# A change to a kernel

A Trainium2 kernel in raw Bass. Each change is traced through the code before it is run; then its result is given, and at the end why.

## The inputs

From the reference program:

~~~python
kernel_name = 'mk_early_fusion_d2_tok_img1024_r4_2ac64b'
~~~

The reference program's inputs, by name, type and shape:

~~~text
x: float32 [32, 3, 224, 224]
txt: float32 [32, 128, 256]
L0_tok_W1: float32 [768, 256]
L0_tok_b1: float32 [256]
L0_tok_W2: float32 [256, 256]
L0_tok_b2: float32 [256]
L0_attn_ema_delta: float32 [256, 16, 1]
L0_attn_ema_alpha: float32 [256, 16, 1]
L0_attn_ema_beta: float32 [256, 16, 1]
L0_attn_ema_gamma: float32 [256, 16]
L0_attn_ema_omega: float32 [256]
L0_attn_ln_w: float32 [256]
L0_attn_ln_b: float32 [256]
L0_attn_Wv: float32 [512, 256]
L0_attn_bv: float32 [512]
L0_attn_Wmx: float32 [1152, 256]
L0_attn_bmx: float32 [1152]
L0_attn_Wh: float32 [256, 512]
L0_attn_bh: float32 [256]
L0_attn_qk_gamma: float32 [2, 128]
L0_attn_qk_beta: float32 [2, 128]
L0_attn_rot_alpha: float32 [1, 128]
L0_attn_rot_beta: float32 [1, 128]
L0_ffn_router_w: float32 [256, 8]
L0_ffn_w1: float32 [8, 256, 256]
L0_ffn_w2: float32 [8, 256, 256]
L0_ffn_shared_gate_up: float32 [256, 512]
L0_ffn_shared_down: float32 [256, 256]
L0_ffn_shared_gate_w: float32 [256, 1]
L1_attn_w_in: float32 [1336, 256]
L1_attn_w_out: float32 [256, 512]
L1_attn_dt_bias: float32 [8]
L1_attn_D: float32 [8]
L1_ffn_theta: float32 [256, 256]
L1_ffn_phi: float32 [256, 256]
L1_ffn_theta_noise: float32 [256, 256]
L1_ffn_phi_noise: float32 [256, 256]
~~~

## The kernel

This version passes the check below. Parts that the changes do not touch are left out, as marked.

~~~python
from contextlib import ExitStack
import numpy as np
# ... lines 3 to 8 stand in the diff
P = 128
IMGS, TOKS, D = 32, 324, 256
PATCHES, TEXT = 196, 128
KC = 768 // P
DC = D // P
HALF = PATCHES // 2
NSTATE = 16
# ... lines 16 to 18 left out
class Stage:
# ... lines 20 to 26 left out
    def sb(self, name, shape, dt=F32):
        return self.ctx.enter_context(self.nc.sbuf_tensor(f"{self.tag}_{name}", shape, dt))
    def ps(self, name, shape):
        return self.ctx.enter_context(self.nc.psum_tensor(f"{self.tag}_{name}", shape, F32))
    def sem(self, name):
        return self.ctx.enter_context(self.nc.semaphore(f"{self.tag}_{name}"))
    def block(self):
        return self.ctx.enter_context(self.nc.Block())
def taps_stage(nc, T, kpad):
    with Stage(nc, "taps") as s:
        par = s.sb("par", [P, 4, DC, NSTATE])
        om = s.sb("om", [P, DC, 1])
        sg = s.sb("sg", [P, 2, DC, NSTATE])
# ... lines 40 to 46 left out
        def _(sp):
# ... lines 48 to 56 left out
        def _(act):
            act.wait_ge(loaded, 80)
            act.activation(sg[:], par[:, 0:2], ACT.Tanh, scale=0.5).then_inc(tanhs, 1)
        @block.vector
        def _(dve):
# ... lines 62 to 85 left out
def embed_stage(nc, T, h0, xn_t):
    with Stage(nc, "emb") as s:
        w1 = s.sb("w1", [P, KC, D])
        w2 = s.sb("w2", [P, DC, D])
# ... lines 90 to 95 left out
        ht = s.sb("ht", [P, 3, D])
        st, mv = s.sb("st", [P, 3, 6]), s.sb("mv", [P, 3, 2])
# ... lines 98 to 100 left out
        ln = s.sb("ln", [P, 6, 3])
        xn = s.sb("xn", [P, 3, D])
# ... lines 103 to 106 left out
        (weights, patches_in, text_in, hid_done, hid_silu, emb_done, ht_ready, init, stats, aggr, rstd, pool_step,
         normed, tr_done, xnt_ready, h0_out, xnt_out) = [s.sem(n) for n in (
# ... lines 109 to 115 left out
        def _(sp):
            for dst, src in ((w1[:], T["tok_W1"].rearrange("(k p) n -> p k n", p=P)),
# ... lines 118 to 123 left out
                sp.dma_start(dst, src).then_inc(weights, 16)
            sp.wait_ge(init, 4)
            with sp.Fori(0, IMGS) as i:
# ... lines 127 to 130 left out
                sp.dma_start(ht[:, 2, :], T["txt"][i]).then_inc(text_in, 16)
# ... lines 132 to 134 left out
        def _(pe):
# ... lines 136 to 152 left out
            def turn(n):
                pe.wait_ge(normed, 3 * n)
                pe.wait_ge(xnt_ready, 2 * n - 2)
# ... lines 156 to 170 left out
        def _(act):
            act.sem_inc(hid_silu, 2)
            act.sem_inc(xnt_ready, 2)
# ... lines 174 to 176 left out
            def silu(i):
                act.wait_ge(hid_done, i + 2)
                act.wait_ge(emb_done, i + 1)
                for f in range(DC):
                    act.activation(g[:, f, :], hid[:, f, :], ACT.Silu, bias=b1[:, f:f + 1]).then_inc(hid_silu, 1)
            def store_rows(i):
                act.wait_ge(ht_ready, i + 2)
                act.wait_ge(text_in, 16 * i + 16)
                act.dma_start(h0[i, 0:PATCHES, :].rearrange("(j p) d -> p j d", j=2),
                              ht[0:HALF, 0:2, :]).then_inc(h0_out, 16)
                act.dma_start(h0[i, PATCHES:TOKS, :], ht[:, 2, :]).then_inc(h0_out, 16)
            def affine(n):
                act.wait_ge(tr_done, n)
                act.wait_ge(xnt_out, 16 * n - 16)
                for c in range(DC):
                    act.activation(xnt[:, c, :], tr[c][:, 0:TOKS], ACT.Identity, bias=lnb[:, c:c + 1],
                                   scale=lnw[:, c:c + 1]).then_inc(xnt_ready, 1)
                act.wait_ge(xnt_ready, 2 * n)
# ... lines 195 to 205 left out
        def _(dve):
            dve.memset(ht[:], 0.0).then_inc(init, 1)
            dve.memset(neg[:], -0.5).then_inc(init, 1)
            dve.memset(eps[:], EPS).then_inc(init, 1)
            dve.sem_inc(init, 1)
# ... lines 211 to 213 left out
            dve.wait_ge(init, 4)
            with dve.Fori(0, IMGS) as i:
# ... lines 216 to 222 left out
                for j in range(3):
                    dve.bn_stats(st[:, j, :], ht[:, j, :]).then_inc(stats, 1)
# ... lines 225 to 227 left out
                for j in range(3):
                    dve.bn_aggr(mv[:, j, :], st[:, j, :]).then_inc(aggr, 1)
                dve.wait_ge(rstd, i + 2)
                dve.wait_ge(tr_done, i + 1)
                for j in range(3):
                    dve.tensor_scalar(xn[:, j, :], ht[:, j, :], mv[:, j, 0:1], ln[:, 5, j:j + 1],
                                      ALU.subtract, ALU.mult).then_inc(normed, 1)
        @block.gpsimd
        def _(pool):
# ... lines 237 to 240 left out
            pool.wait_ge(init, 4)
            with pool.Fori(0, IMGS) as i:
                pool.wait_ge(aggr, 3 * i + 3)
                pool.wait_ge(normed, 3 * i + 3)
                norm_chain(pool, mv, neg, eps, ln, pool_step, 6 * i).then_inc(rstd, 1)
def norm_chain(pool, mv, neg, eps, ln, step, base):
    var = mv[:, :, 1]
    pool.tensor_tensor(ln[:, 0, :], var, eps[:], ALU.add).then_inc(step, 1)
    pool.wait_ge(step, base + 1)
    pool.tensor_tensor(ln[:, 1, :], ln[:, 0, :], neg[:], ALU.pow).then_inc(step, 1)
    pool.wait_ge(step, base + 2)
    pool.tensor_tensor(ln[:, 2, :], ln[:, 1, :], ln[:, 1, :], ALU.mult).then_inc(step, 1)
    pool.wait_ge(step, base + 3)
    pool.tensor_tensor(ln[:, 3, :], ln[:, 2, :], var, ALU.mult).then_inc(step, 1)
    pool.wait_ge(step, base + 4)
    pool.tensor_tensor(ln[:, 3, :], ln[:, 3, :], eps[:], ALU.add).then_inc(step, 1)
    pool.wait_ge(step, base + 5)
    pool.tensor_tensor(ln[:, 4, :], ln[:, 3, :], neg[:], ALU.pow).then_inc(step, 1)
    pool.wait_ge(step, base + 6)
    return pool.tensor_tensor(ln[:, 5, :], ln[:, 4, :], ln[:, 1, :], ALU.mult)
def ema_stage(nc, T, kpad, xn_t, mx):
    QD = 4
    GQ = GROUPS // QD
    with Stage(nc, "ema") as s:
# ... lines 265 to 274 left out
        def _(sp):
# ... lines 276 to 286 left out
        def _(pool):
            pool.memset(toep[:], 0.0).then_inc(cleared, 1)
        @block.scalar
        def _(act):
# ... lines 291 to 295 left out
            for n, (dh, bc, k) in enumerate(work):
# ... lines 297 to 300 left out
                act.activation(o[:, t % 2].rearrange("p t (k d) -> p k d t", k=8)[:, k],
                               banks[n % 4][0:TC].rearrange("p g (j t) -> p (g j) t", j=4), ACT.Silu).then_inc(silu_done, 1)
        @block.tensor
        def _(pe):
            pe.wait_ge(toep_in, 64)
            for n, (dh, bc, k) in enumerate(work):
# ... lines 307 to 319 left out
EXPERTS = 8
MU, SIGMA = 0.707107, 0.282095
ERF_SCALE = 1.0 / (SIGMA * 2.0 ** 0.5)
COLS = 12
GRP = TOKS // COLS
N = COLS * IMGS
class Chain:
    def __init__(self, eng, sem, base):
        self.eng, self.sem, self.at = eng, sem, base
# ... lines 329 to 332 left out
def mix_stage(nc, T, h0, mx, h2):
    with Stage(nc, "mix") as s:
# ... lines 335 to 342 left out
        rot = s.sb("rot", [P, 4])
        trig = s.sb("trig", [P, 2, IMGS])
# ... lines 345 to 354 stand in the diff
        ebase = s.sb("ebase", [P, 3 * EXPERTS])
        ht, mt = s.sb("ht", [P, 3, D]), s.sb("mt", [P, 3, D])
        st, mv, ln = s.sb("st", [P, 3, 6]), s.sb("mv", [P, 3, 2]), s.sb("ln", [P, 6, 3])
        x1, xn, hx = s.sb("x1", [P, 3, D]), s.sb("xn", [P, 3, D]), s.sb("hx", [P, 3, D])
        mxt, xnt = s.sb("mxt", [P, DC, N]), s.sb("xnt", [P, DC, N])
        zt, rt = s.sb("zt", [P, N]), s.sb("rt", [P, 4, N])
        qt, kt = s.sb("qt", [P, N]), s.sb("kt", [P, N])
# ... lines 362 to 364 left out
        hrt = s.sb("hrt", [P, 4, N])
# ... lines 366 to 369 left out
        xft = s.sb("xft", [P, DC, N])
        lg = s.sb("lg", [P, 3, EXPERTS + 1])
        rs = s.sb("rs", [P, 3, 3])
        ex = s.sb("ex", [P, 2, 3, EXPERTS])
        pr = s.sb("pr", [P, 3, EXPERTS])
        cmp = s.sb("cmp", [P, 2, 3, EXPERTS * EXPERTS])
# ... lines 376 to 383 stand in the diff
        down = s.ps("down", [P, 2, 512])
        names = ("weights init rot_step bias_done ht_in mt_in stats aggr rstd pool_step x1_ready xn_ready hx_ready "
# ... lines 386 to 398 stand in the diff
                 (wv[:], T["wv"].rearrange("(c p) n -> p c n", p=P)),
                 (wzr[:], T["wzr"].rearrange("(c p) n -> p c n", p=P)),
                 (wuh[:], T["wuh"].rearrange("(c p) n -> p c n", p=P)),
# ... lines 402 to 418 stand in the diff
                    sp.dma_start(ht[IMGS * b:IMGS * (b + 1)],
                                 h0.rearrange("t (g j b) d -> g b t j d", j=3, b=4)[n, b]
# ... lines 421 to 424 left out
            sp.wait_ge(h2_out, 64 * GRP + 64)
        @block.tensor
        def _(pe):
            pe.wait_ge(weights, LOADED)
            def turn_in(n):
                pe.wait_ge(mt_in, 16 * n + 16)
                pe.wait_ge(xft_ready, 2 * n + 2)
                pe.wait_ge(hr_ready, 3 * n + 3)
                pe.wait_ge(route_step, NROUTE * n + 1)
                for c in range(DC):
                    for j in range(3):
                        mm = pe.transpose(bank[c][:, j * P:(j + 1) * P], mt[:, j, c * P:(c + 1) * P], ident[:])
                mm.then_inc(mt_turned, 1)
                pe.wait_ge(xn_ready, 3 * n + 3)
                pe.wait_ge(pre_ready, 3 * n + 3)
                for c in range(DC):
                    for j in range(3):
                        mm = pe.transpose(bank[2 + c][:, j * P:(j + 1) * P], xn[:, j, c * P:(c + 1) * P], ident[:])
                mm.then_inc(xn_turned, 1)
            def z_r(n, q):
                if q == 0:
                    pe.wait_ge(mxt_ready, 2 * n + 4)
                if q == 2:
                    pe.wait_ge(xnt_ready, 2 * n + 4)
                if q == 4:
                    pe.wait_ge(zr_silu, 5 * n + 1)
                for c in range(DC):
                    mm = pe.matmul(bank[q % 4][:, 0:N], wzr[:, c, q * P:(q + 1) * P], mxt[:, c, :],
                                   start=c == 0, stop=c == DC - 1)
                mm.then_inc(zr_done, 1)
            def scores(n):
                pe.wait_ge(qk_ready, 2 * n + 4)
                pe.wait_ge(zr_silu, 5 * n + 2)
                for j in range(3):
                    for b in range(4):
                        o = j * P + b * IMGS
                        mm = pe.matmul(bank[1][b * IMGS:(b + 1) * IMGS, j * IMGS:(j + 1) * IMGS],
                                       kt[:, o:o + IMGS], qt[:, o:o + IMGS], start=True, stop=True)
                mm.then_inc(sc_done, 1)
            def values(n):
                pe.wait_ge(zr_silu, 5 * n + 5)
                for j, k in enumerate((0, 2, 3)):
                    for c in range(DC):
                        mm = pe.matmul(bank[k][:, :], xnt[:, c, j * P:(j + 1) * P], wv[:, c, :],
                                       start=c == 0, stop=c == DC - 1)
                    mm.then_inc(v_done, 1)
            def attend(n):
                pe.wait_ge(at_ready, 4 * n + 4)
                pe.wait_ge(v_ready, 3 * n + 6)
                for j, k in enumerate((1, 0, 2)):
                    for f in range(4):
                        mm = pe.matmul(bank[k][:, f * P:(f + 1) * P], v[:, j, f * P:(f + 1) * P], at[:, j, :],
                                       start=True, stop=True)
                    mm.then_inc(av_done, 1)
            def update(n):
                for j, k in enumerate((3, 1, 0)):
                    pe.wait_ge(hr_ready, 3 * n + 6)
                    for c in range(DC):
                        pe.matmul(bank[k][:, :], mxt[:, c, j * P:(j + 1) * P], wuh[:, c, :], start=c == 0, stop=False,
                                  skip_group_check=True)
                    for f in range(4):
                        mm = pe.matmul(bank[k][:, D:], hrt[:, f, j * P:(j + 1) * P], wh[:, f, :],
                                       start=False, stop=f == 3, skip_group_check=True)
                    mm.then_inc(uh_done, 1)
            def turn_out(n):
                pe.wait_ge(xf_ready, 3 * n + 3)
                pe.wait_ge(pre_ready, 3 * n + 6)
                for c, k in enumerate((0, 2)):
# ... lines 493 to 495 left out
            def router(n):
                pe.wait_ge(xft_ready, 2 * n + 4)
                for j in range(3):
                    for c in range(DC):
                        mm = pe.matmul(bank[1][:, 16 * j:16 * j + EXPERTS + 1], xft[:, c, j * P:(j + 1) * P],
                                       wr[:, c, :], start=c == 0, stop=c == DC - 1)
                mm.then_inc(rt_done, 1)
# ... lines 503 to 528 stand in the diff
                for q in range(5):
                    z_r(n, q)
                scores(n)
                values(n)
                attend(n)
# ... lines 534 to 558 stand in the diff
            pe.matmul(bank[0][:, 0:IMGS], rotb[:, :, :].rearrange("p a b -> p (a b)"), rotated[:, 0, :],
                      start=True, stop=True).then_inc(bias_done, 1)
            pe.wait_ge(init, INIT)
            attention(0)
            router(0)
            with pe.Fori(0, GRP - 1) as m:
                body(m, m + 1)
# ... lines 566 to 571 stand in the diff
                act.wait_ge(mt_turned, n + 2)
                act.wait_ge(uh_done, 3 * n + 3)
                for c in range(DC):
                    act.activation(mxt[:, c, :], bank[c][:, 0:N], ACT.Copy).then_inc(mxt_ready, 1)
                act.wait_ge(xn_turned, n + 2)
                act.wait_ge(v_done, 3 * n + 3)
                for c in range(DC):
                    act.activation(xnt[:, c, :], bank[2 + c][:, 0:N], ACT.Identity, bias=lnb[:, c:c + 1],
                                   scale=lnw[:, c:c + 1]).then_inc(xnt_ready, 1)
            def evac_zr(n, q):
# ... lines 582 to 584 left out
                if q == 1:
                    act.wait_ge(hr_ready, 3 * n + 3)
                act.activation(zt[:] if q == 0 else rt[:, q - 1, :], bank[q % 4][:, 0:N], ACT.Silu,
                               bias=bzr[:, q:q + 1]).then_inc(zr_silu, 1)
            def silu_v(n):
                act.wait_ge(av_done, 3 * n + 3)
                for j in range(3):
                    act.wait_ge(vb_ready, 3 * n + j + 1)
                    act.activation(v[:, j, :], v[:, j, :], ACT.Silu).then_inc(v_ready, 1)
            def act_uh(n):
                for j in range(3):
                    act.wait_ge(pre_ready, 3 * n + j + 4)
                    act.activation(uh[:, j, 0:D], uh[:, j, 0:D], ACT.Tanh, scale=0.5).then_inc(uh_act, 1)
                    act.activation(uh[:, j, D:], uh[:, j, D:], ACT.Silu).then_inc(uh_act, 1)
            def evac_out(n):
# ... lines 600 to 605 stand in the diff
                act.activation(gate[:], lg[:, :, EXPERTS:], ACT.Tanh,
# ... lines 607 to 615 stand in the diff
                    act.dma_start(h2.rearrange("t (g j b) d -> g b t j d", j=3, b=4)[m, b],
                                  acc[IMGS * b:IMGS * (b + 1)]).then_inc(h2_out, 16)
            def attention(n):
                evac_in(n)
                for q in range(5):
                    evac_zr(n, q)
                silu_v(n)
                act_uh(n)
                evac_out(n)
# ... lines 625 to 645 stand in the diff
            attention(0)
            with act.Fori(0, GRP - 1) as m:
                body(m, m + 1)
            for e in range(9):
                silu_e(GRP - 1, e)
            store(GRP - 1)
# ... lines 652 to 661 stand in the diff
            pool.memset(eps[:], EPS).then_inc(init, 1)
            pool.memset(ebase[:], float(np.float32(np.e))).then_inc(init, 1)
            pool.memset(at[:], 0.0).then_inc(init, 1)
            pool.sem_inc(init, 1)
            pool.wait_ge(init, INIT)
            def rsqrt1(n):
                pool.wait_ge(aggr, 3 * n + 3)
                pool.wait_ge(hx_ready, n + 1)
# ... lines 670 to 678 stand in the diff
                pool.tensor_tensor(ln2[:, 1, :], ln2[:, 0, :], neg[:], ALU.pow).then_inc(rstd2, 1)
            def exps(n):
                pool.wait_ge(route_step, NROUTE * n + 4)
                pool.tensor_tensor(ex[:, 1].rearrange("p j e -> p (j e)"), ebase[:],
# ... lines 683 to 695 stand in the diff
            one(dve.scalar_tensor_tensor(rotated[:, 0, :], trig[:, 0, :], rot[:, 0:1], rotated[:, 1, :],
                                         ALU.mult, ALU.add))
            one(dve.tensor_scalar(rotated[:, 1, :], trig[:, 1, :], rot[:, 3:4], None, ALU.mult))
            one(dve.scalar_tensor_tensor(rotated[:, 2, :], trig[:, 0, :], rot[:, 2:3], rotated[:, 1, :],
                                         ALU.mult, ALU.add))
            one(dve.tensor_copy(rotb[:], rotated[:, 2:3, :].broadcast_to([P, 4, IMGS])))
            one(dve.tensor_tensor(buh[:, D:], buh[:, D:], bh[:], ALU.add))
            dve.wait_ge(bias_done, 1)
            dve.tensor_scalar(biasc[:, 0, :], bank[0][:, 0:IMGS], ERF_SCALE, -MU * ERF_SCALE,
# ... lines 705 to 711 stand in the diff
                dve.wait_ge(rstd, n + 1)
                dve.wait_ge(stats, 3 * n + 3)
# ... lines 714 to 728 stand in the diff
                dve.wait_ge(zr_silu, 5 * n + 1)
                dve.wait_ge(sc_done, n + 1)
                dve.tensor_scalar(qt[:], zt[:], qk[:, 0:1], qk[:, 2:3], ALU.mult, ALU.add).then_inc(qk_ready, 1)
                dve.tensor_scalar(kt[:], zt[:], qk[:, 1:2], qk[:, 3:4], ALU.mult, ALU.add).then_inc(qk_ready, 1)
            def erf(n):
# ... lines 734 to 751 left out
                dve.wait_ge(av_done, 3 * n + 3)
# ... lines 753 to 757 left out
            def bias_v(n):
                dve.wait_ge(av_done, 3 * n + 3)
                for j, k in enumerate((0, 2, 3)):
                    dve.wait_ge(v_done, 3 * n + j + 4)
                    dve.tensor_tensor(v[:, j, :], bank[k][:, :], bv[:], ALU.add).then_inc(vb_ready, 1)
            def times_r(n):
                dve.wait_ge(uh_done, 3 * n + 3)
                for j, k in enumerate((1, 0, 2)):
                    dve.wait_ge(av_done, 3 * n + j + 4)
                    dve.tensor_tensor(hrt[:, :, j * P:(j + 1) * P], bank[k][:, :].rearrange("p (f l) -> p f l", f=4),
                                      rt[:, :, j * P:(j + 1) * P], ALU.mult).then_inc(hr_ready, 1)
            def bias_uh(n):
                dve.wait_ge(h1_ready, n + 1)
                for j, k in enumerate((3, 1, 0)):
                    dve.wait_ge(uh_done, 3 * n + j + 4)
                    dve.tensor_tensor(uh[:, j, :], bank[k][:, :], buh[:], ALU.add).then_inc(pre_ready, 1)
            def combine(n):
                dve.wait_ge(uh_act, 6 * n + 12)
                dve.wait_ge(sum_done, 27 * n + 3)
                u, c = uh[:, :, 0:D], uh[:, :, D:]
                step = Chain(dve, comb_step, 2 * n)
# ... lines 779 to 785 stand in the diff
                dve.wait_ge(stats2, 3 * n + 3)
# ... lines 787 to 792 stand in the diff
                    dve.tensor_scalar(xf[:, j, :], h1[:, j, :], mv2[:, j, 0:1], ln2[:, 1, j:j + 1],
                                      ALU.subtract, ALU.mult).then_inc(xf_ready, 1)
            def route(n):
                dve.wait_ge(rt_done, n + 1)
                step = Chain(dve, route_step, NROUTE * n + 1)
                E3 = [P, 3, EXPERTS]
                dve.wait_ge(gate_tanh, n + 1)
                step(dve.tensor_copy(lg[:], bank[1][:, 0:48].rearrange("p (j x) -> p j x", j=3)[:, :, 0:EXPERTS + 1]))
                step(dve.tensor_reduce(rs[:, 0, :], lg[:, :, 0:EXPERTS], AX.X, ALU.max))
                step(dve.tensor_tensor(ex[:, 0], lg[:, :, 0:EXPERTS], rs[:, 0, :].unsqueeze(2).broadcast_to(E3), ALU.subtract))
                dve.wait_ge(exp_done, n + 2)
# ... lines 804 to 806 left out
                EE = [P, 3, EXPERTS, EXPERTS]
                other = pr[:].unsqueeze(2).broadcast_to(EE)
                own = pr[:].unsqueeze(3).broadcast_to(EE)
                gt, eq = (cmp[:, k].rearrange("p j (a b) -> p j a b", a=EXPERTS) for k in range(2))
                dve.tensor_tensor(gt, other, own, ALU.is_gt)
                step(dve.tensor_tensor(eq, other, own, ALU.is_equal))
                step(dve.tensor_tensor(cmp[:, 1], cmp[:, 1], lower[:].broadcast_to([P, 3, EXPERTS * EXPERTS]), ALU.mult))
                step(dve.tensor_tensor(cmp[:, 0], cmp[:, 0], cmp[:, 1], ALU.add))
                step(dve.tensor_reduce(rank[:], gt, AX.X, ALU.add))
                dve.wait_ge(sum_done, 27 * n + 27)
                step(dve.scalar_tensor_tensor(comb[:, :, 0:EXPERTS], rank[:], 1.5, pr[:], ALU.is_lt, ALU.mult))
# ... lines 818 to 824 stand in the diff
                else:
                    dve.wait_ge(sum_done, 27 * m + 3 * e + 27)
                for j in range(3):
                    dve.scalar_tensor_tensor(acc[:, j, :], down[:, j // 2, (j % 2) * D:(j % 2 + 1) * D],
                                             comb[:, j, e:e + 1], (h1 if e == 0 else acc)[:, j, :],
                                             ALU.mult, ALU.add).then_inc(sum_done, 1)
# ... lines 831 to 870 stand in the diff
HEADS, HD, R = 8, 64, 32
INNER = HEADS * HD
# ... lines 873 to 876 left out
SPAN = sum(WIDTHS)
TURN = 6.283185
ROUND = 1.5 * 2.0 ** 23
PREP = "tA0 tA1 gates ang x0 x1 x2 dd Csh Bsh d0 d1 d2 d3 lt Ga Gb C B z0 z1 z2".split()
AHEAD = ((2,), (3,), (4, 5), (6,), (7,), (), (), (), ())
TAIL = "og0 og1 og2 og3 wo0 wo1 wo2 xe0 xe1 re0 re1 re2".split()
# ... lines 883 to 885 left out
        self.sem, self.per = stage.sem(name), per
# ... lines 887 to 889 left out
    def before(self, n, k=None):
# ... lines 891 to 900 left out
def scan_stage(nc, T, h2, lam_d, out):
    with Stage(nc, "scan") as s:
# ... lines 903 to 915 left out
        ht, res = s.sb("ht", [TC, 3, D]), s.sb("res", [TC, 3, D])
        st, mv, ln = s.sb("st", [TC, 3, 6]), s.sb("mv", [TC, 3, 2]), s.sb("ln", [TC, 2, 3])
        xn, xnt = s.sb("xn", [TC, 3, D]), s.sb("xnt", [P, DC, TOKS])
# ... lines 919 to 958 left out
        weights, init, ffs = s.sem("weights"), s.sem("init"), s.sem("ffs")
        block = s.block()
        INIT = 7
# ... lines 962 to 965 left out
        def before(eng, name, n, k=None):
# ... lines 967 to 971 left out
        def was_read(eng, ring, n, name):
            _, _, read, k = ring.at(name)
            eng.wait_ge(read.sem, read.now(n, k))
        def read_before(eng, ring, n, name):
            _, _, read, k = ring.at(name)
            eng.wait_ge(read.sem, read.before(n, k))
        def used_before(eng, ring, n, name):
            _, full, _, k = ring.at(name)
# ... lines 980 to 1002 left out
        def _(sp):
            for dst, src in loads:
                sp.dma_start(dst, src).then_inc(weights, 16)
            def load(n):
                before(sp, "xn_ready", n)
                sp.dma_start(ht[:], h2[n].rearrange("(j p) d -> p j d", p=TC)).then_inc(S["ht_in"].sem, 16)
# ... lines 1009 to 1027 left out
            def body(n, i, t, f):
                if t is not None:
                    load_res(t)
                if n is not None:
                    load(n)
                if f is not None:
                    store(f)
                if n is not None:
                    shift(n)
                    spread(n)
            sp.wait_ge(init, INIT)
# ... lines 1039 to 1041 left out
        def _(pe):
            pe.wait_ge(weights, LOADED)
            pe.wait_ge(init, INIT)
            pe.wait_ge(ffs, 5)
            def fill(ring, n, name, matmuls, after=()):
                bank, full, read, k = ring.at(name)
                latest = {read: k - 1}
                for piece in after:
                    _, _, other, m = ring.at(piece)
# ... lines 1051 to 1108 left out
            def scores(i, h):
                if h == 0:
                    was_read(pe, prep, i, "C")
                    was_read(pe, prep, i, "B")
                wait(pe, "a_done", 8 * i + 8 + h)
                r = slice(64 * (h % 2), 64 * (h % 2) + 64)
                for j in range(3):
                    o = 0 if j < 2 else WIDTHS[1]
                    mm = pe.matmul(rot[0:TC, min(j, 1), o:o + WIDTHS[j]], kr[r, h // 2, j * TC:(j + 1) * TC],
                                   qr[r, h // 2, j * TC:], start=True, stop=True)
                mm.then_inc(S["rot_done"].sem, 1)
# ... lines 1120 to 1158 left out
            def body(n, i, t, f):
# ... lines 1160 to 1219 left out
        def _(act):
            act.wait_ge(ffs, 4)
            act.activation(ff[:, 0], ff[:, 2], ACT.Sin, scale=TURN).then_inc(ffs, 1)
            act.wait_ge(init, INIT)
            def copy_turned(n, c):
                bank, read = filled(act, prep, n, f"tA{c}")
                act.activation(xnt[:, c, :], bank[:, 0:TOKS], ACT.Copy).then_inc(read, 1)
# ... lines 1227 to 1241 left out
            def copy_x(n, j):
# ... lines 1243 to 1247 left out
                act.activation(x[:, j, :], bank[0:TC, :], ACT.Copy).then_inc(read, 1)
            def copy_shared(n, name, dst):
                bank, read = filled(act, prep, n, name)
                act.activation(dst[:], bank[0:NSH, 0:TOKS], ACT.Copy).then_inc(read, 1)
            def copy_g(n, name, o, w):
                bank, read = filled(act, prep, n, name)
                before(act, "a_done", n)
                act.activation(gsh[:, o:o + w], bank[0:TC, 0:w], ACT.Copy).then_inc(read, 1)
# ... lines 1256 to 1261 left out
            def silu_z(n, j):
                before(act, "og_ready", n, j + 1)
                bank, read = filled(act, prep, n, f"z{j}")
                act.activation(zs[:, j, :], bank[0:TC, :], ACT.Silu).then_inc(read, 1)
# ... lines 1266 to 1274 left out
            def copy_tail(t, name, dst):
                bank, read = filled(act, tail, t, name)
                act.activation(dst, bank[:, 0:TOKS], ACT.Copy).then_inc(read, 1)
# ... lines 1278 to 1285 left out
            def body(n, i, t, f):
# ... lines 1287 to 1337 left out
        def _(pool):
            for sig in Signal.every:
                pool.sem_inc(sig.sem, sig.per)
            pool.memset(neg[:], -0.5).then_inc(init, 1)
            pool.memset(eps[:], EPS).then_inc(init, 1)
            pool.memset(ones[:], 1.0).then_inc(init, 1)
            pool.memset(xs[:], 0.0).then_inc(init, 1)
            pool.sem_inc(init, 1)
            pool.wait_ge(init, INIT)
# ... lines 1347 to 1373 left out
            def body(n, i, t, f):
                if n is not None:
                    rsqrt(n, "aggr", "xn_ready", mv, ln, "rs_step", "rstd")
                if t is not None:
                    rsqrt(t, "aggr2", "xe_ready", mv2, ln2, "rs_step2", "rstd2")
                if n is not None:
                    beta_x(n)
                    gamma_x(n)
                    d_x(n)
            run(pool, body)
        @block.vector
        def _(dve):
# ... lines 1386 to 1392 left out
            dve.sem_inc(init, 2)
            dve.wait_ge(init, INIT)
            def stats_of(n, src, st_, mv_, stats, aggr, rstd):
                before(dve, rstd, n)
                for j in range(3):
                    dve.bn_stats(st_[:, j, :], src[:, j, :]).then_inc(S[stats].sem, 1)
# ... lines 1399 to 1402 left out
            def norm(n, src, dst, mv_, ln_, rstd, ready):
                now(dve, rstd, n)
                for j in range(3):
                    dve.tensor_scalar(dst[:, j, :], src[:, j, :], mv_[:, j, 0:1], ln_[:, 1, j:j + 1],
                                      ALU.subtract, ALU.mult).then_inc(S[ready].sem, 1)
            def gates(n):
                before(dve, "al_exp", n)
                before(dve, "gate_tanh", n)
                bank, _ = filled(dve, prep, n, "gates")
                step = Chain(dve, S["g_step"].sem, NG * n + NG)
                gv = bank[0:TC, 0:72].rearrange("p (j g) -> p j g", g=24)
                _, _, read, _ = prep.at("gates")
# ... lines 1415 to 1419 left out
            def softplus(n):
                a, _, w, b, r, s_, s2, p = (gx[:, k] for k in range(8))
# ... lines 1422 to 1453 left out
            def angle(n, q):
# ... lines 1455 to 1459 left out
                bank, _ = filled(dve, prep, n, f"d{q}")
# ... lines 1461 to 1465 left out
            def reduce_angles(n):
                now(dve, "turns", n)
                dve.tensor_scalar(th[:, 1], th[:, 0], ROUND, ROUND, ALU.add, ALU.subtract).then_inc(S["r_step"].sem, 1)
                now(dve, "r_step", n)
                dve.tensor_tensor(th[:, 2], th[:, 0], th[:, 1], ALU.subtract).then_inc(S["angles"].sem, 1)
            def copy_lam(n):
                bank, _ = filled(dve, prep, n, "lt")
# ... lines 1473 to 1520 left out
            def residual(t, j):
# ... lines 1522 to 1524 left out
                bank, _ = filled(dve, tail, t, f"wo{j}")
# ... lines 1526 to 1536 left out
            def body(n, i, t, f):
# ... lines 1538 to 1610 left out
    T = {"patches": x.transpose(0, 2, 1, 3).reshape(IMGS, P, KC * PATCHES), "txt": a["txt"],
         "tok_W1": a["L0_tok_W1"], "tok_b1": cols(a["L0_tok_b1"]), "tok_W2": a["L0_tok_W2"], "tok_b2": a["L0_tok_b2"],
         "delta": a["L0_attn_ema_delta"][:, :, 0], "alpha": a["L0_attn_ema_alpha"][:, :, 0],
         "beta": a["L0_attn_ema_beta"][:, :, 0], "gamma": a["L0_attn_ema_gamma"], "omega": cols(a["L0_attn_ema_omega"]),
         "ln_w": cols(a["L0_attn_ln_w"]), "ln_b": cols(a["L0_attn_ln_b"]), "ident": np.eye(P, dtype=np.float32)}
# ... lines 1616 to 1655 left out
    T = {k: nc.dram_tensor(f"in_{k}", v.shape, mybir.dt.from_np(v.dtype), kind="ExternalInput").ap()
         for k, v in arrays.items()}
# ... lines 1658 to 1661 left out
~~~

## The check

Each version is built for the chip and then run in the instruction-level simulator with its race detector on. The run must end, and the outputs must be finite and agree with the reference within bounds. A version can fail by a data race, a semaphore race, a deadlock, NaN or inf, wrong values, a read of memory that it has not written, or a refusal by the build. The simulator fills memory that was never written with NaN and refuses most reads of bytes that still belong to an earlier tile.

## Change 1, to the kernel above

~~~diff
--- before.py
+++ after.py
@@ -3,6 +3,7 @@
 import concourse.bass as bass
 from concourse import mybir
 F32 = mybir.dt.float32
+F32R = mybir.dt.float32r
 ALU = mybir.AluOpType
 ACT = mybir.ActivationFunctionType
 AX = mybir.AxisListType
@@ -345,10 +346,9 @@
         rotated = s.sb("rotated", [P, 3, IMGS])
         rotb = s.sb("rotb", [P, 4, IMGS])
         biasc = s.sb("biasc", [P, 1, IMGS])
-        w1 = s.sb("w1", [P, EXPERTS, DC, D])
-        w2 = s.sb("w2", [P, EXPERTS, DC, D])
-        wgu = s.sb("wgu", [P, DC, 2 * D])
-        wsd = s.sb("wsd", [P, DC, D])
+        w1 = s.sb("w1", [P, 2, EXPERTS + 2, DC, D], F32R)
+        w2 = s.sb("w2", [P, 2, EXPERTS + 1, DC, D], F32R)
+        raw = s.sb("raw", [P, 2, 2, DC, D])
         wr = s.sb("wr", [P, DC, EXPERTS + 1])
         lower = s.sb("lower", [P, 1, EXPERTS * EXPERTS])
         neg, eps, hold = s.sb("neg", [P, 3]), s.sb("eps", [P, 3]), s.sb("hold", [P, 1])
@@ -376,8 +376,10 @@
         rank = s.sb("rank", [P, 3, EXPERTS])
         gate = s.sb("gate", [P, 3, 1])
         comb = s.sb("comb", [P, 3, EXPERTS + 1])
+        xfr = s.sb("xfr", [P, 2, DC, N], F32R)
         he = s.sb("he", [P, DC, N])
-        sg, hs = s.sb("sg", [P, DC, N]), s.sb("hs", [P, DC, N])
+        her = s.sb("her", [P, 2, 2, DC, N], F32R)
+        sg = s.sb("sg", [P, DC, N])
         acc = s.sb("acc", [P, 3, D])
         bank = [s.ps(f"bank{k}", [P, 512]) for k in range(4)]
         up = s.ps("up", [P, DC, 512])
@@ -386,13 +388,14 @@
                  "mt_turned xn_turned mxt_ready xnt_ready zr_done zr_silu qk_ready sc_done erf_step at_ready v_done "
                  "vb_ready v_ready av_done hr_ready uh_done pre_ready uh_act comb_step h1_ready stats2 aggr2 rstd2 "
                  "pool_step2 xf_ready xft_done xft_ready rt_done gate_tanh route_step exp_done comb_ready up_done "
-                 "eh_silu sh_mult down_done sum_done h2_out").split()
+                 "eh_silu sh_mult down_done sum_done h2_out raw_high raw_used xft_high xft_low he_high he_low sh_high").split()
         (weights, init, rot_step, bias_done, ht_in, mt_in, stats, aggr, rstd, pool_step, x1_ready, xn_ready, hx_ready,
          mt_turned, xn_turned, mxt_ready, xnt_ready, zr_done, zr_silu, qk_ready, sc_done, erf_step, at_ready, v_done,
          vb_ready, v_ready, av_done, hr_ready, uh_done, pre_ready, uh_act, comb_step, h1_ready, stats2, aggr2, rstd2,
          pool_step2, xf_ready, xft_done, xft_ready, rt_done, gate_tanh, route_step, exp_done, comb_ready, up_done,
-         eh_silu, sh_mult, down_done, sum_done, h2_out) = [s.sem(x) for x in names]
+         eh_silu, sh_mult, down_done, sum_done, h2_out, raw_high, raw_used, xft_high, xft_low, he_high, he_low, sh_high) = [s.sem(x) for x in names]
         block = s.block()
+        raw_in = [s.sem(f"raw_in{k}") for k in range(2)]
         NERF, NROUTE = 16, 11
         INIT = 7
         loads = [(ident[:], T["ident"]), (lnw[:], T["ln_w"]), (lnb[:], T["ln_b"]),
@@ -402,17 +405,23 @@
                  (wh[:], T["wh"].rearrange("(c p) n -> p c n", p=P)),
                  (bv[:], T["bv"].broadcast_to([P, 512])), (buh[:], T["buh"].broadcast_to([P, 512])),
                  (bh[:], T["bh"].broadcast_to([P, D])), (bzr[:], T["bzr"]), (qk[:], T["qk"]), (rot[:], T["rot"]),
-                 (trig[:], T["trig"]), (w1[:], T["w1"].rearrange("e (c p) n -> p e c n", p=P)),
-                 (w2[:], T["w2"].rearrange("e (c p) n -> p e c n", p=P)),
-                 (wgu[:], T["wgu"].rearrange("(c p) n -> p c n", p=P)),
-                 (wsd[:], T["wsd"].rearrange("(c p) n -> p c n", p=P)),
+                 (trig[:], T["trig"]),
                  (wr[:], T["wr"].rearrange("(c p) n -> p c n", p=P)),
                  (lower[:, 0, :], T["lower"].broadcast_to([P, EXPERTS * EXPERTS]))]
         LOADED = 16 * len(loads)
+        pairs = [(w, e, 2, T[name][e:e + 2].rearrange("e (c p) n -> p e c n", p=P))
+                 for w, name in ((w1, "w1"), (w2, "w2")) for e in range(0, EXPERTS, 2)]
+        pairs += [(w1, EXPERTS, 2, T["wgu"].rearrange("(c p) (e n) -> p e c n", p=P, e=2)),
+                  (w2, EXPERTS, 1, T["wsd"].rearrange("(c p) (e n) -> p e c n", p=P, e=1))]
+        PARTS = ((1, 0), (0, 1), (0, 0))
         @block.sync
         def _(sp):
             for dst, src in loads:
                 sp.dma_start(dst, src).then_inc(weights, 16)
+            for k, (_, _, count, src) in enumerate(pairs):
+                if k >= 2:
+                    sp.wait_ge(raw_used, k - 1)
+                sp.dma_start(raw[:, k % 2, 0:count], src).then_inc(raw_in[k % 2], 16)
             with sp.Fori(0, GRP) as n:
                 sp.wait_ge(hx_ready, n + 1)
                 for b in range(4):
@@ -503,26 +512,24 @@
             def up_proj(m, e):
                 if e == 0:
                     pe.wait_ge(sh_mult, m + 1)
-                    pe.wait_ge(xft_ready, 2 * m + 4)
+                    pe.wait_ge(xft_low, m + 2)
                 else:
                     pe.wait_ge(eh_silu, 9 * m + e)
                 for f in range(DC):
                     for c in range(DC):
-                        w = w1[:, e, c, f * P:(f + 1) * P] if e < EXPERTS else \
-                            wgu[:, c, (e - EXPERTS) * D + f * P:(e - EXPERTS) * D + (f + 1) * P]
-                        mm = pe.matmul(up[:, f, 0:N], w, xft[:, c, :], start=c == 0, stop=c == DC - 1)
+                        for a, b in PARTS:
+                            mm = pe.matmul(up[:, f, 0:N], w1[:, a, e, c, f * P:(f + 1) * P], xfr[:, b, c, :],
+                                           start=(a, c) == (1, 0), stop=(a, b, c) == (0, 0, DC - 1))
                 mm.then_inc(up_done, 1)
             def down_proj(m, e):
-                if e < EXPERTS:
-                    pe.wait_ge(eh_silu, 9 * m + e + 1)
-                else:
-                    pe.wait_ge(sh_mult, m + 2)
+                pe.wait_ge(he_low, 9 * m + e + 2)
                 pe.wait_ge(sum_done, 27 * m + 3 * e + 27)
-                src, w = (he, w2[:, e]) if e < EXPERTS else (hs, wsd)
                 for j in range(3):
                     for f in range(DC):
-                        mm = pe.matmul(down[:, j // 2, (j % 2) * D:(j % 2 + 1) * D], src[:, f, j * P:(j + 1) * P],
-                                       w[:, f, :], start=f == 0, stop=f == DC - 1)
+                        for a, b in PARTS:
+                            mm = pe.matmul(down[:, j // 2, (j % 2) * D:(j % 2 + 1) * D],
+                                           her[:, e % 2, b, f, j * P:(j + 1) * P], w2[:, a, e, f, :],
+                                           start=(a, f) == (1, 0), stop=(a, b, f) == (0, 0, DC - 1))
                 mm.then_inc(down_done, 1)
             def attention(n):
                 turn_in(n)
@@ -534,25 +541,21 @@
                 update(n)
                 turn_out(n)
             def body(m, n):
-                def both(e, *between):
-                    up_proj(m, e)
-                    if n is not None:
-                        for f in between:
-                            f()
+                between = {}
+                if n is not None:
+                    between = {0: (lambda: turn_in(n),), 1: (lambda: z_r(n, 0), lambda: z_r(n, 1), lambda: z_r(n, 2)),
+                               2: (lambda: z_r(n, 3), lambda: z_r(n, 4), lambda: scores(n)), 3: (lambda: values(n),),
+                               4: (lambda: attend(n),), 5: (lambda: update(n),)}
+                up_proj(m, 0)
+                for e in range(EXPERTS):
+                    for part in between.get(e, ()):
+                        part()
+                    up_proj(m, e + 1)
                     down_proj(m, e)
-                both(0)
-                both(1, lambda: turn_in(n))
-                both(2, lambda: z_r(n, 0), lambda: z_r(n, 1), lambda: z_r(n, 2))
-                both(3, lambda: z_r(n, 3), lambda: z_r(n, 4), lambda: scores(n))
-                both(4, lambda: values(n))
-                both(5, lambda: attend(n))
-                both(6, lambda: update(n))
-                both(7)
-                up_proj(m, 8)
-                up_proj(m, 9)
+                up_proj(m, EXPERTS + 1)
                 if n is not None:
                     turn_out(n)
-                down_proj(m, 8)
+                down_proj(m, EXPERTS)
                 if n is not None:
                     router(n)
             pe.wait_ge(rot_step, 6)
@@ -566,6 +569,9 @@
             body(GRP - 1, None)
         @block.scalar
         def _(act):
+            for k, (w, e, count, _) in enumerate(pairs):
+                act.wait_ge(raw_in[k % 2], 16 * (k // 2) + 16)
+                act.activation(w[:, 0, e:e + count], raw[:, k % 2, 0:count], ACT.Copy).then_inc(raw_high, 1)
             act.wait_ge(weights, LOADED)
             act.wait_ge(init, INIT)
             def evac_in(n):
@@ -600,6 +606,8 @@
                 act.wait_ge(xft_done, n + 2)
                 for c, k in enumerate((0, 2)):
                     act.activation(xft[:, c, :], bank[k][:, 0:N], ACT.Copy).then_inc(xft_ready, 1)
+                act.wait_ge(xft_ready, 2 * n + 4)
+                act.activation(xfr[:, 0], xft[:], ACT.Copy).then_inc(xft_high, 1)
             def tanh_gate(n):
                 act.wait_ge(route_step, NROUTE * n + 2)
                 act.wait_ge(comb_ready, n + 1)
@@ -607,9 +615,15 @@
                                scale=0.5).then_inc(gate_tanh, 1)
             def silu_e(m, e):
                 act.wait_ge(up_done, 10 * m + e + 1)
-                if e < EXPERTS:
-                    act.wait_ge(down_done, 9 * m + e + 1)
-                act.activation((he if e < EXPERTS else sg)[:], up[:, :, 0:N], ACT.Silu).then_inc(eh_silu, 1)
+                if e == EXPERTS:
+                    act.wait_ge(sh_mult, m + 1)
+                    act.activation(sg[:], up[:, :, 0:N], ACT.Silu).then_inc(eh_silu, 1)
+                    return
+                act.wait_ge(he_low, 9 * m + e + 1)
+                act.activation(he[:], up[:, :, 0:N], ACT.Silu).then_inc(eh_silu, 1)
+                act.wait_ge(eh_silu, 9 * m + e + 1)
+                act.wait_ge(down_done, 9 * m + (2, 1)[e] if e < 2 else 9 * m + e + 1)
+                act.activation(her[:, e % 2, 0], he[:], ACT.Copy).then_inc(he_high, 1)
             def store(m):
                 act.wait_ge(sum_done, 27 * m + 54)
                 for b in range(4):
@@ -625,21 +639,20 @@
                 tanh_gate(n)
             def body(m, n):
                 silu_e(m, 0)
+                evac_in(n)
                 silu_e(m, 1)
-                evac_in(n)
-                silu_e(m, 2)
                 for q in range(3):
                     evac_zr(n, q)
-                silu_e(m, 3)
+                silu_e(m, 2)
                 for q in range(3, 5):
                     evac_zr(n, q)
+                silu_e(m, 3)
+                silu_v(n)
                 silu_e(m, 4)
-                silu_v(n)
                 silu_e(m, 5)
-                silu_e(m, 6)
                 act_uh(n)
-                silu_e(m, 7)
-                silu_e(m, 8)
+                for e in range(6, EXPERTS + 1):
+                    silu_e(m, e)
                 evac_out(n)
                 tanh_gate(n)
                 store(m)
@@ -652,10 +665,10 @@
         @block.gpsimd
         def _(pool):
             for sem, credit in ((hx_ready, 1), (mt_turned, 1), (xn_turned, 1), (uh_done, 3), (v_done, 3), (qk_ready, 2),
-                                (hr_ready, 3), (av_done, 3), (comb_ready, 1), (down_done, 1), (h1_ready, 1),
+                                (hr_ready, 3), (av_done, 3), (comb_ready, 1), (down_done, 2), (he_low, 1), (xft_low, 1), (h1_ready, 1),
                                 (xft_done, 1), (rstd, 1), (rstd2, 1), (xft_ready, 2), (pre_ready, 3), (gate_tanh, 1),
                                 (route_step, 1), (sc_done, 1), (v_ready, 3), (uh_act, 6), (sum_done, 27), (sh_mult, 1),
-                                (h2_out, 64), (xn_ready, 0), (mxt_ready, 2), (xnt_ready, 2), (exp_done, 1)):
+                                (h2_out, 64), (mxt_ready, 2), (xnt_ready, 2), (exp_done, 1)):
                 if credit:
                     pool.sem_inc(sem, credit)
             pool.memset(neg[:], -0.5).then_inc(init, 1)
@@ -670,9 +683,7 @@
                 norm_chain(pool, mv, neg, eps, ln, pool_step, 6 * n).then_inc(rstd, 1)
             def rsqrt2(n):
                 pool.wait_ge(aggr2, 3 * n + 3)
-                if isinstance(n, int):
-                    pool.wait_ge(init, INIT)
-                else:
+                if not isinstance(n, int) or n > 0:
                     pool.wait_ge(xf_ready, 3 * n)
                 pool.tensor_tensor(ln2[:, 0, :], mv2[:, :, 1], eps[:], ALU.add).then_inc(pool_step2, 1)
                 pool.wait_ge(pool_step2, n + 1)
@@ -683,13 +694,20 @@
                                    ex[:, 0].rearrange("p j e -> p (j e)"), ALU.pow).then_inc(exp_done, 1)
             rsqrt1(0)
             rsqrt2(0)
+            rsqrt1(1)
             exps(0)
-            with pool.Fori(1, GRP) as n:
-                rsqrt1(n)
+            with pool.Fori(1, GRP - 1) as n:
                 rsqrt2(n)
+                rsqrt1(n + 1)
                 exps(n)
+            rsqrt2(GRP - 1)
+            exps(GRP - 1)
         @block.vector
         def _(dve):
+            for k, (w, e, count, _) in enumerate(pairs):
+                dve.wait_ge(raw_high, k + 1)
+                dve.tensor_tensor(w[:, 1, e:e + count], raw[:, k % 2, 0:count], w[:, 0, e:e + count], ALU.subtract
+                                  ).then_inc(raw_used, 1)
             dve.wait_ge(weights, LOADED)
             one = Chain(dve, rot_step, 0)
             one(dve.tensor_scalar(rotated[:, 1, :], trig[:, 1, :], rot[:, 1:2], None, ALU.mult))
@@ -705,7 +723,7 @@
                               ALU.mult, ALU.add).then_inc(init, 1)
             dve.sem_inc(init, 1)
             dve.wait_ge(init, INIT)
-            def norm_in(n):
+            def stats_in(n):
                 dve.wait_ge(ht_in, 64 * n + 64)
                 for j in range(3):
                     dve.bn_stats(st[:, j, :], ht[:, j, :]).then_inc(stats, 1)
@@ -714,15 +732,17 @@
                 dve.memset(hold[:], 0.0)
                 for j in range(3):
                     dve.bn_aggr(mv[:, j, :], st[:, j, :]).then_inc(aggr, 1)
+            def norm_twice(n):
                 dve.wait_ge(rstd, n + 2)
+                dve.wait_ge(xn_turned, n + 1)
+                for j in range(3):
+                    dve.tensor_scalar(xn[:, j, :], ht[:, j, :], mv[:, j, 0:1], ln[:, 5, j:j + 1],
+                                      ALU.subtract, ALU.mult).then_inc(xn_ready, 1)
+            def norm_once(n):
                 dve.wait_ge(h1_ready, n + 1)
                 for j in range(3):
                     dve.tensor_scalar(x1[:, j, :], ht[:, j, :], mv[:, j, 0:1], ln[:, 1, j:j + 1],
                                       ALU.subtract, ALU.mult).then_inc(x1_ready, 1)
-                dve.wait_ge(xn_turned, n + 1)
-                for j in range(3):
-                    dve.tensor_scalar(xn[:, j, :], ht[:, j, :], mv[:, j, 0:1], ln[:, 5, j:j + 1],
-                                      ALU.subtract, ALU.mult).then_inc(xn_ready, 1)
                 dve.wait_ge(x1_ready, 3 * n + 3)
                 dve.tensor_tensor(hx[:], ht[:], x1[:], ALU.add).then_inc(hx_ready, 1)
             def make_qk(n):
@@ -779,7 +799,7 @@
                 step(dve.tensor_tensor(c, c, x1[:], ALU.subtract))
                 step(dve.scalar_tensor_tensor(c, u, 1.0, c, ALU.add, ALU.mult))
                 dve.scalar_tensor_tensor(h1[:], c, 0.5, hx[:], ALU.mult, ALU.add).then_inc(h1_ready, 1)
-            def norm_out(n):
+            def stats_out(n):
                 dve.wait_ge(h1_ready, n + 2)
                 for j in range(3):
                     dve.bn_stats(st2[:, j, :], h1[:, j, :]).then_inc(stats2, 1)
@@ -787,6 +807,7 @@
                 dve.memset(hold[:], 0.0)
                 for j in range(3):
                     dve.bn_aggr(mv2[:, j, :], st2[:, j, :]).then_inc(aggr2, 1)
+            def norm_out(n):
                 dve.wait_ge(rstd2, n + 2)
                 dve.wait_ge(xft_done, n + 1)
                 for j in range(3):
@@ -818,7 +839,7 @@
                 dve.wait_ge(gate_tanh, n + 2)
                 dve.tensor_scalar(comb[:, :, EXPERTS:], gate[:], 0.5, 0.5, ALU.mult, ALU.add).then_inc(comb_ready, 1)
             def add_expert(m, e):
-                dve.wait_ge(down_done, 9 * m + e + 2)
+                dve.wait_ge(down_done, 9 * m + e + 3)
                 if e == 0:
                     dve.wait_ge(comb_ready, m + 2)
                     dve.wait_ge(h2_out, 64 * m + 64)
@@ -831,40 +852,73 @@
             def gate_shared(m):
                 dve.wait_ge(up_done, 10 * m + 10)
                 dve.wait_ge(eh_silu, 9 * m + 9)
-                dve.tensor_tensor(hs[:], sg[:], up[:, :, 0:N], ALU.mult).then_inc(sh_mult, 1)
+                dve.wait_ge(he_low, 9 * m + 9)
+                dve.tensor_tensor(he[:], sg[:], up[:, :, 0:N], ALU.mult).then_inc(sh_mult, 1)
+                dve.wait_ge(sh_mult, m + 2)
+                dve.wait_ge(down_done, 9 * m + 9)
+                dve.tensor_copy(her[:, 0, 0], he[:]).then_inc(sh_high, 1)
+                dve.wait_ge(sh_high, m + 1)
+                dve.tensor_tensor(her[:, 0, 1], he[:], her[:, 0, 0], ALU.subtract).then_inc(he_low, 1)
+            def low_e(m, e):
+                dve.wait_ge(he_high, 8 * m + e + 1)
+                dve.tensor_tensor(her[:, e % 2, 1], he[:], her[:, e % 2, 0], ALU.subtract).then_inc(he_low, 1)
+            def low_xft(n):
+                dve.wait_ge(xft_high, n + 1)
+                dve.tensor_tensor(xfr[:, 1], xft[:], xfr[:, 0], ALU.subtract).then_inc(xft_low, 1)
             def attention(n):
-                norm_in(n)
+                stats_in(n)
+                norm_twice(n)
+                norm_once(n)
                 make_qk(n)
                 erf(n)
                 bias_v(n)
                 times_r(n)
                 bias_uh(n)
                 combine(n)
+                stats_out(n)
                 norm_out(n)
+                stats_in(n + 1)
+                low_xft(n)
                 route(n)
-            def body(m, n):
-                norm_in(n)
-                for e in range(3):
-                    add_expert(m, e)
+            def body(m, n, after):
+                norm_twice(n)
+                low_e(m, 0)
+                norm_once(n)
+                low_e(m, 1)
+                add_expert(m, 0)
                 make_qk(n)
-                add_expert(m, 3)
+                low_e(m, 2)
+                add_expert(m, 1)
+                low_e(m, 3)
+                add_expert(m, 2)
                 erf(n)
                 bias_v(n)
+                low_e(m, 4)
+                add_expert(m, 3)
+                times_r(n)
+                low_e(m, 5)
                 add_expert(m, 4)
-                times_r(n)
+                bias_uh(n)
+                low_e(m, 6)
                 add_expert(m, 5)
-                bias_uh(n)
+                low_e(m, 7)
+                combine(n)
                 add_expert(m, 6)
-                combine(n)
+                stats_out(n)
                 norm_out(n)
                 add_expert(m, 7)
                 gate_shared(m)
+                if after is not None:
+                    stats_in(after)
                 add_expert(m, 8)
+                low_xft(n)
                 route(n)
             attention(0)
-            with dve.Fori(0, GRP - 1) as m:
-                body(m, m + 1)
+            with dve.Fori(0, GRP - 2) as m:
+                body(m, m + 1, m + 2)
+            body(GRP - 2, GRP - 1, None)
             for e in range(EXPERTS):
+                low_e(GRP - 1, e)
                 add_expert(GRP - 1, e)
             gate_shared(GRP - 1)
             add_expert(GRP - 1, EXPERTS)
~~~

### Trace

1. Hunks in order.
- New `F32R`. `w1` becomes [P,2,10,2,256] and `w2` [P,2,9,2,256], both F32R. `raw` [P,2,2,2,256] is new; `wgu` and `wsd` go.
- `xfr` and `her` are new F32R buffers, `hs` goes. Seven semaphores are added, plus `raw_in[0..1]` after `s.block()`.
- Four weight loads become ten `pairs` through `raw`.
- PE: `up_proj` and `down_proj` run three products (`PARTS`), and up e+1 is issued before down e.
- ACT splits high parts and is reordered.
- Pool: `down_done` credit 2, new `he_low` and `xft_low` credits, `rsqrt1` one group ahead.
- DVE: low parts, split norms, `stats_in` one group ahead.

2. Space. New: 40960 + 36864 + 8192 + 6144 + 12288 = 104448 B. Removed: 38912 for old weights and 3072 for `hs`, so growth is 62464 B. Printed names, plus shapes inferred from use (`wv` 4096, `wzr` 5120, `v`, `uh`, `hrt` 6144 each, and so on), come to about 205000 B, with some 3000 B assumed for hidden erf temporaries. The Trainium skill's SBUF page gives about 208 KiB usable, 212992 B. The exact sum needs hidden lines; nothing printed overflows. PSUM is 4 + 2 + 2 = 8 banks, unchanged.

3. Weight ring. Does DMA k overwrite `raw` still being read? `sp.wait_ge(raw_used, k - 1)`: k=2 needs 1, set by DVE's subtraction of pair 0, itself behind `raw_high` 1, so both readers of slot 0 are finished. k=9 needs 8, meaning pair 7 is used. ACT's wait is 16*(k//2)+16: pairs 0 and 1 at 16, pairs 8 and 9 at 80. Each slot semaphore has one DMA in flight. PE first reads `w1` behind `xft_low` 2, which DVE raises after all ten subtractions, and those follow ACT's copies. The ring holds.

4. Layout. `"(c p) (e n) -> p e c n"` with e=2 puts gate columns 0:256 at expert 8 and up columns 256:512 at 9, matching the old `(e - EXPERTS) * D`. `wsd` lands at `w2` index 8. This `wgu` source has steps p 512, e 256, c 65536, n 1: e and c do not fold together, unlike the w1 slices (e 65536, c 32768). Would this DMA be refused? The Trainium skill does not state a dimension limit for a plain copy. It stays a build risk without a deciding line.

5. Matmul groups. `PARTS` starts with (1,0), so `(a, c) == (1, 0)` is true once, on the first product; stop is true once, on (0,0,1). The same holds over f in `down_proj`. Both operands are F32R, written by ACT or DVE instructions whose outputs are declared F32R. High*high + high*low + low*high omits only low*low, so values should stay near fp32.

6. `her` slots. `down_done` starts at 2, and down (m,e) leaves 9m+e+3. Slot 0 at e=0 was last read by (m-1,8), which leaves 9m+2; the wait is 9m+2. Slot 1 at e=1 was last read by (m-1,7), 9m+1; the wait is 9m+1. For e=5 the reader is e=3, 9m+6, and the wait is 9m+6. Shared (slot 0) follows e=6: 9m+9, matching `dve.wait_ge(down_done, 9 * m + 9)`. With m=0, credit 2 meets e=0 and e=1. `add_expert` waits 9m+e+3, exactly its own down.

7. `he`. `he_low` is 9m+e+2 after low e; ACT waits 9m+e+1 before overwriting. For (1,0) that is 10 = credit 1 + 9. `gate_shared` overwrites `he` after `he_high` 8m+8 was waited in `low_e(m, 7)`. Its chain closes on `sh_mult` m+2 and `sh_high` m+1. `sg` is guarded by `sh_mult` m+1.

8. `xfr`. Can ACT overwrite it while up 9 of m reads it? ACT has only seen up 8. However `xft_done, n + 2` comes from `turn_out(n)`, which PE issues after `up_proj(m, EXPERTS + 1)`; the TensorE page says MATMULs complete in program order. Low parts follow `xft_high`. The next `xft` write waits through `turn_out(n+1)` and `xf_ready`, which DVE raises after `low_xft(n)`.

9. `up` PSUM: up 0 waits `sh_mult` m+1, up e waits `eh_silu` 9m+e, so e=9 follows silu 8. `down`: `sum_done` 27m+3e+27 means add e-1 is finished; e=8 needs 27m+51 = 27 + 27m + 24.

10. Moved statistics. Does `stats_in(n+1)` destroy `mv` while needed? Both norms of n precede it and are covered by DVE's wait for `x1_ready` 3n+3 in `norm_once(n)`, and pool's reading is covered by `rstd`, which for argument n+1 is waited to n+2, `rsqrt1(n)` done. `ht` is reloaded after `hx_ready`, and `hx` follows both norms. `ln` is rewritten after `hx_ready` n+1 in `rsqrt1(n)`, which is past `norm_once(n-1)`.

11. Deadlock, body m, n=m+1. PE up 0 and `turn_in(n)` need `norm_twice(n)`, DVE's first item. ACT silu 0 lets low 0 pass; `evac_in` needs only `turn_in`. Up 1, down 0 (low 0), silu 1, low 1, add 0 follow. z_r 0..2, up 2, down 1 run; ACT zr0 feeds `make_qk`, then silu 2, low 2, add 1. Scores needs `make_qk`; up 3, silu 3, low 3, down 2, add 2. Values, then `bias_v`, then `silu_v` before silu 4, and low 4 stands after `bias_v`. Attend, `times_r`, low 5, add 4; update, `bias_uh`, `act_uh`, silu 6, low 6. Low 7, combine, add 6; down 7 precedes up 9; up 9 lets `gate_shared` run; `turn_out` has `norm_out`; down 8, add 8, router, route. No cycle appears.

12. Pool: `exps(n)` stands behind `rsqrt1(n+1)`, needing `aggr` 3n+6 from `stats_in(n+1)`, issued before `route(n)`. The last trip, m=25, has `after=None`, and pool skips rsqrt1(27). DVE's loop m=0..24 covers stats 2..26; attention(0) covers 1. The tail m=26 runs low e then add e against PE's up e+1, down e, with no loop back. `rsqrt2` loses its `init` wait, but pool has passed `INIT` already.

13. `raw_in` is entered after the Block, so the exit stack frees it first. `Stage`'s exit lines are left out; no effect can be shown.

14. No counter, slot or order breaks. The riskiest new access is `her[:, e % 2, 0]` rewritten under `down_proj`, closed by `9 * m + (2, 1)[e] if e < 2 else 9 * m + e + 1`. Residual risk lies with the build: space within about 8 KB, and the `wgu` pattern. The forecast is a pass.

Verdict before the run: it passes the check (chance of passing: 66 in 100).

### Result

The version passed the check.

## Why change 1 passed

A near version failed with a semaphore race:

~~~text
SemaphoreRace: Activation (I-1865) waits for semaphore $182 mix_raw_in >= 32, which can be met by SP (I-881) (incremented it to 16), SP (I-882) (incremented it to 32) and also by SP (I-883) (incremented it to 48), SP (I-884) (incremented it to 64): on hardware the wait may pass after either.
~~~

From that version to this one (the hunks that bear on the fault; one other is left out):

~~~diff
--- before.py
+++ after.py
@@ -389,11 +389,12 @@
                  "vb_ready v_ready av_done hr_ready uh_done pre_ready uh_act comb_step h1_ready stats2 aggr2 rstd2 "
                  "pool_step2 xf_ready xft_done xft_ready rt_done gate_tanh route_step exp_done comb_ready up_done "
-                 "eh_silu sh_mult down_done sum_done h2_out raw_in raw_high raw_used xft_high xft_low he_high he_low sh_high").split()
+                 "eh_silu sh_mult down_done sum_done h2_out raw_high raw_used xft_high xft_low he_high he_low sh_high").split()
         (weights, init, rot_step, bias_done, ht_in, mt_in, stats, aggr, rstd, pool_step, x1_ready, xn_ready, hx_ready,
          mt_turned, xn_turned, mxt_ready, xnt_ready, zr_done, zr_silu, qk_ready, sc_done, erf_step, at_ready, v_done,
          vb_ready, v_ready, av_done, hr_ready, uh_done, pre_ready, uh_act, comb_step, h1_ready, stats2, aggr2, rstd2,
          pool_step2, xf_ready, xft_done, xft_ready, rt_done, gate_tanh, route_step, exp_done, comb_ready, up_done,
-         eh_silu, sh_mult, down_done, sum_done, h2_out, raw_in, raw_high, raw_used, xft_high, xft_low, he_high, he_low, sh_high) = [s.sem(x) for x in names]
+         eh_silu, sh_mult, down_done, sum_done, h2_out, raw_high, raw_used, xft_high, xft_low, he_high, he_low, sh_high) = [s.sem(x) for x in names]
         block = s.block()
+        raw_in = [s.sem(f"raw_in{k}") for k in range(2)]
         NERF, NROUTE = 16, 11
         INIT = 7
@@ -421,6 +422,5 @@
                 if k >= 2:
                     sp.wait_ge(raw_used, k - 1)
-                for e in range(count):
-                    sp.dma_start(raw[:, k % 2, e], src[:, e]).then_inc(raw_in, 16)
+                sp.dma_start(raw[:, k % 2, 0:count], src).then_inc(raw_in[k % 2], 16)
             with sp.Fori(0, GRP) as n:
                 sp.wait_ge(hx_ready, n + 1)
@@ -571,5 +571,5 @@
         def _(act):
             for k, (w, e, count, _) in enumerate(pairs):
-                act.wait_ge(raw_in, 16 * sum(p[2] for p in pairs[:k + 1]))
+                act.wait_ge(raw_in[k % 2], 16 * (k // 2) + 16)
                 act.activation(w[:, 0, e:e + count], raw[:, k % 2, 0:count], ACT.Copy).then_inc(raw_high, 1)
             act.wait_ge(weights, LOADED)
~~~

The weight ring could most easily have broken, because two loads are in flight at the start: `sp.wait_ge(raw_used, k - 1)` applies only from k = 2.

In the near version both slots counted on one `raw_in`. Pair 0 brought it to 32 (SP I-881, I-882) and pair 1 to 64 (I-883, I-884). ACT's first wait was for 32. The message says I-883 and I-884 can also meet it, so ACT could copy pair 0 before it had landed.

The Trainium skill's page "DMA: Bandwidth & Descriptors" gives the rule: up to 16 engines finish independently, so two in-flight DMAs on one semaphore can fill each other's count. It asks for one semaphore per in-flight slot. A stale copy on a chip is therefore possible for the near version, but it was not run there.

Here `.then_inc(raw_in[k % 2], 16)` gives each slot its own count, with one DMA per pair. ACT waits for `16 * (k // 2) + 16`. DMA 2, the next on `raw_in[0]`, is issued only after `raw_used` 1. That increment follows DVE's subtraction, `raw_high` 1, and so ACT's wait for 16. Only DMA 0 can meet that wait, and the same chain repeats up to pair 9, which waits for 80.

The trace in hindsight. The forecast was right. Step 3 decided it: "Each slot semaphore has one DMA in flight", with the chain through `raw_used` recounted correctly.

Step 11 is false in two places. "PE up 0 and `turn_in(n)` need `norm_twice(n)`": up 0 waits only for `sh_mult` m+1 and `xft_low` m+2. "`evac_in` needs only `turn_in`": it also waits for `uh_done` and `v_done` at 3n+3, which for n = 1 is 6, the credit 3 plus group 0's three. Neither makes a cycle.

The pass settles the build doubts of steps 2 and 4, space and the `wgu` pattern. Step 2's total used inferred shapes and an assumed 3000 B for hidden temporaries; step 13 rested on left-out exit lines.

To carry over. When a change streams loads through a ring of buffers, count the DMAs that can be in flight on each semaphore at every wait, and check that the next DMA on that semaphore is issued only after the earlier wait has passed, or after the increments that this wait counts have arrived.
